# A change to a kernel

A Trainium2 kernel in raw Bass. Each change is traced through the code before it is run; then its result is given, and at the end why.

## The inputs

From the reference program:

~~~python
kernel_name = 'mk_adaln_ffn_d1_seqx_r4_2280d0'
~~~

The reference program's inputs, by name, type and shape:

~~~text
x: float32 [64, 64, 512]
cond_2048: float32 [64, 512]
L0_cond_coupling: float32 [512, 512]
L0_cond_bias: float32 [512]
L0_ffn_gate_w: float32 [8, 512]
L0_ffn_gate_bias: float32 [8]
L0_ffn_shared_gw: float32 [1408, 512]
L0_ffn_shared_dw: float32 [512, 704]
L0_ffn_up_w: float32 [8, 704, 512]
L0_ffn_down_w: float32 [8, 512, 352]
~~~

## The kernel

This version passes the check below. Parts that the changes do not touch are left out, as marked.

~~~python
from contextlib import ExitStack
import numpy as np
import concourse.bass as bass
from concourse import mybir
F32 = mybir.dt.float32
F16 = mybir.dt.float16
I32 = mybir.dt.int32
ACT = mybir.ActivationFunctionType
ALU = mybir.AluOpType
AXIS = mybir.AxisListType
P = 128
B, T, N = 64, 64, 512
NC = N // P
E = 8
H = 352
TOKENS = B * T
TILES = TOKENS // P
STEPS = P // B
STAGES = 4
GS = STEPS * STAGES
UP = NC * 2 * H
HK = [(k, min(P, H - k)) for k in range(0, H, P)]
WC = UP + len(HK) * N
DT, EPS, ALPHA, BETA, CLAMP = 0.01, 0.08, 0.7, 0.8, 20.0
STEP = [DT / 2, DT / 2, DT, DT / 6]
SW = 2.0 ** 8
SX = 2.0 ** 11
ST = 2.0 ** 15
SH = 2.0 ** 4
ROW = N + 1 + E
IOW = 16 * -(-ROW // 16)
REGION = TOKENS + P
NO_ROWS = E * REGION
TAGS = 4
SLOTS = (TOKENS * 2 + E * (P - 1)) // P + 1
GROUPS = (2,) * 16
FIRST_OF = [sum(GROUPS[:g]) for g in range(len(GROUPS) + 1)]
GM = max(GROUPS)
assert FIRST_OF[-1] == TILES
def full_tiles(tiles):
    return -(-(2 * P * tiles - E * (P - 1)) // P)
def group_of(tile):
    return sum(first <= tile for first in FIRST_OF[1:])
def listed_groups(n):
    return sum(first < n - 1 for first in FIRST_OF[1:])
FIRST = NC + 1
PIECES = [(2 * H, P)] * NC + [(N, hn) for _, hn in HK]
PIECE_AT = [2 * sum(cols for cols, _ in PIECES[:n]) for n in range(len(PIECES))]
W16 = 2 * WC
AHEAD = 3 * 4 * H
PER = len(PIECES)
NP = (E + 2) * PER
BY_POOL = [n % PER >= (NC if n < 2 * PER else PER // 2) for n in range(NP)]
HI_AT = {1: [0], 2: [1], 3: [2], 4: [3], 5: [4, 5], 6: [6], 7: [7, 8], 8: [9, 10], 9: [11], 10: [12], 11: [13]}
for n in range(2 * PER, NP):
    HI_AT.setdefault(12 + (n - 2 * PER) * 50 // (NP - 2 * PER), []).append(n)
LO_AT = {g + 1: at for g, at in HI_AT.items()}
LOAD_AT = {}
# ... lines 59 to 62 left out
XFIRST_TILE = max(LO_AT) // GS + 1
ROUTE_FIRST = [((), (), (), (), ()),
# ... lines 65 to 71 left out
ROUTE_SECOND = [((), (), (), (25,), (26,)),
# ... lines 73 to 79 left out
ROUTE_LAST = [((), (), (), (), ()),
# ... lines 81 to 87 left out
NROUTE, ENTER = 44, 33
def route_of(tile):
    if tile == TILES:
        return len(GROUPS) - 1, ROUTE_LAST
    if tile in FIRST_OF[1:]:
        return group_of(tile - 1), ROUTE_FIRST
    if tile - 1 in FIRST_OF[1:]:
        return group_of(tile - 2), ROUTE_SECOND
    return None
# ... lines 97 to 101 left out
XTILE = X_AT.index(2)
assert all(X_AT[XTILE:])
XFIRST = X0[TILES + 1]
JOBS0 = [0, 0]
JOB_OF = []
for n in range(1, TILES + 1):
    JOB_OF += [JOBS0[n] + 2 + x for x in range(X_AT[n])]
    JOBS0.append(JOBS0[n] + 2 + X_AT[n])
JOB_OF += [JOBS0[TILES + 1] + x for x in range(SLOTS - XFIRST)]
class Pos:
    def __init__(self, tile, jobs=None, xjobs=None):
        self.tile = tile
        self.jobs0 = JOBS0[tile] if jobs is None else jobs
        self.x0 = X0[tile] if xjobs is None else xjobs
    def tiles(self, per, off=0, local=0):
        return per * (self.tile + off) + local
    def jobs(self, j):
        return self.jobs0 + j
    def xjobs(self, x, per=1, local=0):
        return per * (self.x0 + x) + local
ENDING = Pos(TILES)
def tail_pos(it):
    return Pos(TILES + 1, JOBS0[TILES + 1] + 2 * it, XFIRST + 2 * it)
NTAIL = (SLOTS - XFIRST) // 2
assert SLOTS % 2 == 0
def build(nc, drive, cond, rows, coupling, bias, gate, gate_bias, up, down, out, xs):
    with ExitStack() as ctx:
        def sb(name, shape, dt=F32):
            return ctx.enter_context(nc.sbuf_tensor(name, shape, dt))
        def pb(name, shape, dt=F32):
            return ctx.enter_context(nc.psum_tensor(name, shape, dt))
# ... lines 133 to 145 left out
        th = sb("th", [P, 2, NC, B], F16)
        drv = [sb(f"drv{i}", [P, NC, B]) for i in range(STEPS)]
        qp = sb("qp", [P, 2, NC, P], F16)
        hid = sb("hid", [P, H])
        ht = sb("ht", [P, 2, len(HK), P], F16)
        io = sb("io", [P, 2, GM, IOW])
        res = sb("res", [P, N])
# ... lines 153 to 171 left out
        idx = sb("idx", [P, 2, 2, GM], I32)
        fill_idx = r["o1"][:, 0:E].bitcast(I32)
        todo = sb("todo", [1, 2 * SLOTS], I32)
        tok = [sb(f"tok{i}", [P, 1], I32) for i in range(TAGS)]
        ws = [cols[:, 6 + i:7 + i] for i in range(TAGS)]
        ps_rk = pb("ps_rk", [P, NC, B])
        ps_g = pb("ps_g", [P, 512])
        ps_u = pb("ps_u", [P, 512])
        ps_t = pb("ps_t", [P, len(HK), P])
        ps_y = pb("ps_y", [P, N])
        ps_l = pb("ps_l", [P, 512])
        ps_n = pb("ps_n", [P, 512])
        tanh_bank = pb("tanh", [P, 2, NC, B])
        tanh, cube = tanh_bank[:, 0], tanh_bank[:, 1]
        RANK, TOTAL, LIST = 0, GM * E, GM * E + E
        names = ("blank cond_in consts_in consts set_up zeroed bias_rdy "
# ... lines 188 to 190 left out
                 "tanh_rdy th_rdy tl_rdy sq_rdy rk_mm cubic_rdy base_rdy next_raw q_rdy "
                 "v_rdy w_rdy p_rdy p0_rdy half_base ref_rdy ref2_rdy z_rdy third_rdy drv_in0 drv_in1 d_rdy "
                 "qsum psum1 psum3 psum3a psum4 qh_rdy qp_rdy "
                 "up_mm sg_rdy h_rdy ht_mm hth_rdy hts_rdy y_mm lg_mm sc_rdy route "
                 "chosen_rdy rank_mm idx_rdy list_rdy list_mm todo_rdy "
                 "rows_rdy tags_rdy sending sent10 sent11 sent20 sent21 stored res_in res_rdy "
                 "x_t_in0 x_t_in1 tag_in0 tag_in1 tag_in2 tag_in3 y_rdy y_free fill_rdy fill_in filled_up").split()
        s = {n: ctx.enter_context(nc.semaphore(n)) for n in names}
        first_buf = [half.bitcast(F32) for half in late]
        def all_sent(eng, groups):
            for odd in range(2):
                tiles = sum(GROUPS[odd:groups:2])
                if tiles:
                    eng.wait_ge(s[f"sent1{odd}"], 16 * tiles)
                    eng.wait_ge(s[f"sent2{odd}"], 16 * tiles)
        def p_ready(eng, pos, i):
            k, st = i % STAGES, i // STAGES
            if k == 0:
                eng.wait_ge(s["p0_rdy"], pos.tiles(STEPS, 0, st + 1))
            else:
                eng.wait_ge(s["p_rdy"], pos.tiles(3 * STEPS, 0, 3 * st + k))
        def piece(n):
            e, k = divmod(n, PER)
            cols, pp = PIECES[k]
            at = e * W16 + PIECE_AT[k]
            raw = arena[0:pp, at + AHEAD:at + AHEAD + 2 * cols].bitcast(F32)
            return raw, arena[0:pp, at:at + cols], arena[0:pp, at + cols:at + 2 * cols]
        def up_load(eng, e):
            at = e * W16 + AHEAD
            eng.dma_start(arena[:, at:at + 2 * UP].bitcast(F32), up[e - 2 if e >= 2 else E + e]).then_inc(s[f"w_up{e}"], 16)
        def down_load(eng, e):
            if e == E + 1:
                eng.wait_ge(s["w_lo"], FIRST)
            for k, (h0, hn) in enumerate(HK):
                eng.dma_start(piece(e * PER + NC + k)[0], down[e - 2 if e >= 2 else E + e, h0:h0 + hn, :]).then_inc(
                    s[f"w_down{e}"], 16)
        def split_until(eng, n):
            eng.wait_ge(s["w_lo"], FIRST + n - sum(BY_POOL[:n]))
            if sum(BY_POOL[:n]):
                eng.wait_ge(s["w_lo_pool"], sum(BY_POOL[:n]))
        def piece_hi(eng, n):
            raw, hi, _ = piece(n)
            e, k = divmod(n, PER)
            if k == 0:
                eng.wait_ge(s[f"w_up{e}"], 16)
            if k == NC:
                eng.wait_ge(s[f"w_down{e}"], 16 * len(HK))
            split_until(eng, max(n - 2, 0))
            eng.activation(hi, raw, ACT.Copy, scale=SW).then_inc(s["w_hi"], 1)
        def piece_scaled(eng, n):
            raw, _, _ = piece(n)
            eng.activation(raw, raw, ACT.Copy, scale=SW).then_inc(s["w_scaled"], 1)
        def piece_lo(eng, n):
            raw, hi, lo = piece(n)
            if BY_POOL[n]:
                eng.wait_ge(s["w_scaled"], sum(BY_POOL[:n + 1]))
                eng.tensor_tensor(lo, raw, hi, ALU.subtract).then_inc(s["w_lo_pool"], 1)
                return
            eng.wait_ge(s["w_hi"], FIRST + n + 1)
            eng.scalar_tensor_tensor(lo, raw, SW, hi, ALU.mult, ALU.subtract).then_inc(s["w_lo"], 1)
        first_buf = first_buf + [qp[:].rearrange("p a b c -> p (a b c)").bitcast(F32), hid[:]]
        first_pieces = [(coupling[:, k, :], N, cw[:, 0, k, :], cw[:, 1, k, :]) for k in range(NC)]
        first_pieces.append((gate, NC * E, gw[:, 0].rearrange("p a b -> p (a b)"), gw[:, 1].rearrange("p a b -> p (a b)")))
        block = ctx.enter_context(nc.Block())
        @block.sync
        def _(sp):
            sp.dma_start(q[0][:], cond).then_inc(s["cond_in"], 16)
            for n, (src, cols, _, _) in enumerate(first_pieces):
                sp.dma_start(first_buf[n][:, 0:cols], src).then_inc(s[f"w_in{n}"], 16)
            sp.dma_start(bias_sb[:], bias).then_inc(s["consts_in"], 16)
            sp.dma_start(gb[:], gate_bias.rearrange("(a n) -> a n", a=1).to_broadcast([P, E])).then_inc(s["consts_in"], 16)
# ... lines 262 to 270 left out
            def drive_in(pos, st):
                t = pos.tiles(STEPS, 0, st + STEPS)
                sp.wait_ge(s["qsum"], pos.tiles(3 * STEPS, 0, 3 * st + 2))
                sp.dma_start(drv[st][:], drive[t]).then_inc(s[f"drv_in{st}"], 16)
            def expert_rows_in(pos, x, row):
                slot = pos.xjobs(x)
                if slot >= 2:
                    sp.wait_ge(s["up_mm"], JOB_OF[slot - 2] + 1)
                sp.dma_start_transpose(x_t[slot % 2][:], xs[bass.ds(row, P), 0:N].bitcast(F16)).then_inc(
                    s[f"x_t_in{slot % 2}"], 16)
            def expert_tags_in(pos, x, row, e):
                slot = pos.xjobs(x)
                if slot >= TAGS:
                    sp.wait_ge(s["y_free"], 16 * (slot - TAGS + 1))
                tag_in = s[f"tag_in{slot % TAGS}"]
                sp.dma_start(tok[slot % TAGS][:].bitcast(F32), xs[bass.ds(row, P), N:N + 1],
                             allow_slow_non_contiguous=True).then_inc(tag_in, 16)
                sp.dma_start(ws[slot % TAGS], xs[bass.ds(row, P), bass.ds(e + (N + 1), 1)],
                             allow_slow_non_contiguous=True).then_inc(tag_in, 16)
            def rows_of_state(pos):
                g = group_of(pos.tile - 1)
                j = pos.tile - 1 - FIRST_OF[g]
                sp.wait_ge(s["qp_rdy"], pos.tiles(STEPS))
                if g >= 2 and j == 0:
                    sp.wait_ge(s[f"sent1{g % 2}"], 16 * sum(GROUPS[g % 2:g:2]))
                    sp.wait_ge(s[f"sent2{g % 2}"], 16 * sum(GROUPS[g % 2:g:2]))
                sp.dma_start_transpose(io[:, g % 2, j, 0:N].bitcast(F16).rearrange("p (c n) -> p c n", n=P),
                                       qp[:].rearrange("p a k t -> p (a k t)")).then_inc(s["rows_rdy"], 16)
            def listed(pos, x0, x1, off, most):
                at, n = pos.xjobs(x0, 1, off), x1 - x0
                _, found = nc.values_load_multi_w_load_instructions(
                    todo[0:1, at:at + n],
                    engines=[mybir.EngineType.SP], min_val=0, max_val=most)
                return dict(zip(range(x0, x1), found))
            def rows_of(pos, x0, x1):
                return listed(pos, x0, x1, 0, NO_ROWS)
            def experts_of(pos, x0, x1):
                return listed(pos, x0, x1, SLOTS, E - 1)
            def residual_in(pos):
                r0 = pos.tiles(P, -1)
                sp.wait_ge(s["stored"], pos.tiles(16))
                sp.dma_start(res[:], rows[r0:r0 + P, :]).then_inc(s["res_in"], 16)
            def result_out(pos):
                r0 = pos.tiles(P, -1)
                sp.wait_ge(s["res_rdy"], pos.tiles(1))
                sp.dma_start(out[r0:r0 + P, :], res[:]).then_inc(s["stored"], 16)
            def tile_part(pos, chain, ffn, experts, last=False):
                if ffn:
                    rows_of_state(pos)
                if experts:
                    listed_now = listed_groups(pos.tile)
                    sp.wait_ge(s["todo_rdy"], listed_now)
                    row = rows_of(pos, 0, 3 if last else 2)
                    all_sent(sp, listed_now)
                    expert_rows_in(pos, 0, row[0])
                    e = experts_of(pos, 0, 3 if last else 2)
                for i in range(GS):
                    if pos.tiles(GS, 0, i) in LOAD_AT:
                        e, is_up = LOAD_AT[pos.tiles(GS, 0, i)]
                        (up_load if is_up else down_load)(sp, e + 2)
                    if ffn and i == 1:
                        residual_in(pos)
                    if chain and i == 3:
                        drive_in(pos, 0)
                    if experts and i == 3:
                        expert_rows_in(pos, 1, row[1])
                        expert_tags_in(pos, 0, row[0], e[0])
                    if ffn and i == 6:
                        result_out(pos)
                    if chain and i == 7:
                        drive_in(pos, 1)
                    if experts and i == 7:
                        expert_tags_in(pos, 1, row[1], e[1])
                    if last and i == 6:
                        all_sent(sp, len(GROUPS))
                        sp.dma_start(io[:, 0, 0, 0:ROW], xs[NO_ROWS:NO_ROWS + P, :]).then_inc(s["fill_in"], 16)
                    if last and i == 7:
                        expert_rows_in(pos, 2, row[2])
                return (row[2], e[2]) if last else None
# ... lines 350 to 353 left out
                    split_until(sp, NP)
                tile_part(Pos(n), n < TILES - 1, n > 0, X_AT[n] > 0)
            third_job = tile_part(ENDING, False, True, True, True)
            sp.wait_ge(s["todo_rdy"], len(GROUPS))
            pos = tail_pos(0)
            expert_rows_in(pos, 1, rows_of(pos, 1, 2)[1])
            expert_tags_in(pos, 0, *third_job)
            sp.wait_ge(s["filled_up"], 16 * E)
            sp.wait_ge(s["todo_rdy"], len(GROUPS) + 1)
            for it in range(1, NTAIL):
                pos = tail_pos(it)
# ... lines 365 to 374 left out
        def _(pool):
# ... lines 376 to 427 left out
            def send_rows(g, j):
                pool.wait_ge(s["rows_rdy"], 16 * (FIRST_OF[g] + j + 1))
                pool.wait_ge(s["tags_rdy"], g + 1)
                pool.wait_ge(s["idx_rdy"], g + 1)
                pool.sem_inc(s["sending"], 1)
                for a in range(2):
                    pool.indirect_dma_start(
                        out=xs[:, :], out_offset=bass.IndirectOffsetOnAxis(ap=idx[:, g % 2, a, j:j + 1], axis=0),
                        in_=io[:, g % 2, j, 0:ROW], in_offset=None).then_inc(s[f"sent{a + 1}{g % 2}"], 16)
            def fill_up(experts):
                for e in experts:
                    pool.indirect_dma_start(
                        out=xs[:, :], out_offset=bass.IndirectOffsetOnAxis(ap=fill_idx[:, e:e + 1], axis=0),
                        in_=io[:, 0, 0, 0:ROW], in_offset=None).then_inc(s["filled_up"], 16)
            def add_result(pos, x):
                if pos.x0 + x > 0:
                    pool.wait_ge(s["y_free"], pos.xjobs(x, 16, 0))
                pool.wait_ge(s["y_rdy"], pos.xjobs(x, 1, 1))
                pool.sem_inc(s["sending"], 1)
                pool.indirect_dma_start(
                    out=out[:, :], out_offset=bass.IndirectOffsetOnAxis(ap=tok[pos.xjobs(x) % TAGS][:, 0:1], axis=0),
                    in_=y[pos.xjobs(x) % 2][:], in_offset=None, compute_op=ALU.add).then_inc(s["y_free"], 16)
            def tile_part(pos, chain, before):
                for i in range(GS):
                    if chain:
                        stage(pos, i)
                    for n in LO_AT.get(pos.tiles(GS, 0, i), ()):
                        if BY_POOL[n]:
                            piece_lo(pool, n)
                    if before and i == 0:
                        pool.wait_ge(s["stored"], pos.tiles(16))
                        add_result(pos, -2)
                    if before and i == 2:
                        add_result(pos, -1)
                    if chain and pos.tile - 1 in FIRST_OF[1:] and i in (2, 4):
                        send_rows(group_of(pos.tile - 2), i // 2 - 1)
                    if not chain and i in (5, 6):
                        send_rows(len(GROUPS) - 1, i - 5)
                    if not chain and i == 7:
                        pool.wait_ge(s["fill_in"], 16)
                        pool.wait_ge(s["fill_rdy"], 1)
                        fill_up(range(E // 2))
# ... lines 470 to 482 left out
        def _(act):
# ... lines 484 to 497 left out
            def velocity(pos, i):
                g, k = pos.tiles(GS, 0, i), i % STAGES
                act.wait_ge(s["v_rdy"], g + 1)
                act.activation(vel[:], vel[:], ACT.Copy, scale=STEP[k] * EPS * BETA).then_inc(s["w_rdy"], 1)
            def third(pos, st):
                act.wait_ge(s["z_rdy"], pos.tiles(STEPS, 0, st + 1))
                act.activation(drv[st][:], drv[st][:], ACT.Copy, scale=1.0 / 3.0).then_inc(s["third_rdy"], 1)
            tanh_of(Pos(0), 0)
            for n, (_, cols, hi, _) in enumerate(first_pieces):
                act.wait_ge(s[f"w_in{n}"], 16)
                act.activation(hi, first_buf[n][:, 0:cols], ACT.Copy, scale=SW).then_inc(s["w_hi"], 1)
            def gate_of(pos, j):
                act.wait_ge(s["up_mm"], pos.jobs(j) + 1)
                act.activation(hid[:], ps_g[:, 0:H], ACT.Silu, scale=1.0 / (SW * SX)).then_inc(s["sg_rdy"], 1)
            def hidden_lead(pos, j):
                act.wait_ge(s["ht_mm"], pos.jobs(j) + 1)
                act.activation(ht[:, 0], ps_t[:], ACT.Copy).then_inc(s["hth_rdy"], 1)
            def scores(pos):
                g = group_of(pos.tile - 1)
                m = GROUPS[g] * E
                act.wait_ge(s["lg_mm"], pos.tiles(1))
                act.activation(r["z"][:, 0:m], ps_l[:, 0:m], ACT.Copy, scale=1.0 / (SW * SX))
                act.activation(r["zt"][:, 0:m], ps_l[:, 0:m], ACT.Silu, scale=1.0 / (SW * SX))
                act.activation(r["sc"][:, 0:m], ps_l[:, 0:m], ACT.Tanh, scale=0.5 / (SW * SX)).then_inc(s["sc_rdy"], 1)
            def weighted(pos, x, j):
                act.wait_ge(s["y_mm"], pos.jobs(j) + 1)
                slot = pos.xjobs(x)
                act.wait_ge(s[f"tag_in{slot % TAGS}"], 32 * (slot // TAGS + 1))
                if slot >= 2:
                    act.wait_ge(s["y_free"], 16 * (slot - 1))
                act.activation(y[slot % 2][:], ps_y[:], ACT.Identity, scale=ws[slot % TAGS]).then_inc(s["y_rdy"], 1)
            def tile_part(pos, chain, ffn, experts, before):
                for i in range(GS):
                    if chain and i % STAGES:
                        velocity(pos, i)
                    if before and i == 0:
                        hidden_lead(pos, -1)
                    if ffn and i in (1, 3):
                        gate_of(pos, i // 2)
                    if experts and i in (5, 7):
                        gate_of(pos, i // 2)
                    if ffn and i in (2, 4):
                        hidden_lead(pos, i // 2 - 1)
                    if experts and i == 6:
                        hidden_lead(pos, 2)
                    if chain and i % STAGES == 0:
                        velocity(pos, i)
                    for n in HI_AT.get(pos.tiles(GS, 0, i), ()):
                        piece_hi(act, n)
                    if chain:
                        tanh_of(pos, i + 1)
                        for n in HI_AT.get(pos.tiles(GS, 0, i), ()):
                            if BY_POOL[n]:
                                piece_scaled(act, n)
                        if i % STAGES == 1:
                            third(pos, i // STAGES)
                        if i % STAGES == STAGES - 1:
                            st = i // STAGES
                            if ffn and st == 0:
                                act.wait_ge(s["rows_rdy"], pos.tiles(16))
                            act.activation(qp[:, 0, :, st * B:(st + 1) * B], q[0][:], ACT.Copy,
                                           scale=SX).then_inc(s["qh_rdy"], 1)
                    if pos.tile in FIRST_OF[1:] and i == 0:
                        scores(pos)
                    if before and i == 1:
                        weighted(pos, -1, -1)
                    if experts and i == 7:
                        weighted(pos, 0, 2)
            def tail_part(pos):
                for x in range(2):
                    gate_of(pos, x)
                    weighted(pos, x - 1, x - 1)
                    hidden_lead(pos, x)
            for n in range(TILES + 1):
                if n == 1:
                    act.wait_ge(s["stored"], 16)
                tile_part(Pos(n), n < TILES, n > 0, X_AT[n] > 0, n > 0 and X_AT[n - 1] > 0)
            pos = tail_pos(0)
            hidden_lead(pos, -1)
            for it in range(NTAIL):
                tail_part(tail_pos(it))
            weighted(Pos(0, JOBS0[TILES + 1] + 2 * NTAIL, SLOTS), -1, -1)
        @block.vector
        def _(dve):
# ... lines 582 to 594 left out
            def next_tile(pos):
                return Pos(pos.tile + 1)
            def drive_of(pos, st):
                dve.wait_ge(s[f"drv_in{st}"], pos.tiles(16, 0, 16))
                stt(drv[st][:], drv[st][:], DT / 2, bias_sb[:].rearrange("p (c o) -> p c o", o=1).to_broadcast([P, NC, B]),
                    ALU.mult, ALU.add).then_inc(s["d_rdy"], 1)
# ... lines 601 to 629 left out
            def next_state(pos, i):
                k, st = i % STAGES, i // STAGES
                g, t = pos.tiles(GS, 0, i), pos.tiles(STEPS, 0, st)
                if k == 2:
                    dve.wait_ge(s["v_rdy"], g + 1)
                    dve.wait_ge(s["qsum"], 3 * t + 1)
                dve.wait_ge(s["base_rdy"], g + 1)
                dve.wait_ge(s["rk_mm"], g + 1)
                if k == 3:
                    stt(base[:], ps_rk[:], STEP[k] / (SW * ST), base[:], ALU.mult, ALU.add).then_inc(s["next_raw"], 1)
                    dve.wait_ge(s["next_raw"], t + 1)
                    dve.tensor_scalar(q[0][:], base[:], -CLAMP, CLAMP, ALU.max, ALU.min).then_inc(s["q_rdy"], 1)
                else:
                    stt(q[k + 1][:], ps_rk[:], STEP[k] / (SW * ST), base[:], ALU.mult, ALU.add).then_inc(s["q_rdy"], 1)
# ... lines 644 to 659 left out
            def tanh_rest(pos, i):
                dve.wait_ge(s["sq_rdy"], pos.tiles(GS, 0, i + 2))
                stt(th[:, 1], tanh, ST, th[:, 0], ALU.mult, ALU.subtract).then_inc(s["tl_rdy"], 1)
            def state_rest(pos, st, off=0):
                cols = slice(st * B, (st + 1) * B)
                dve.wait_ge(s["qh_rdy"], pos.tiles(STEPS, off, st + 1))
                stt(qp[:, 1, :, cols], q[0][:], SX, qp[:, 0, :, cols], ALU.mult, ALU.subtract).then_inc(s["qp_rdy"], 1)
            def end_of_tile(pos):
                state_rest(pos, STEPS - 1, -1)
                if pos.tile - 2 in FIRST_OF[1:]:
                    list_out(listed_groups(pos.tile))
            def routing(g, numbers, skipped=0):
# ... lines 672 to 675 left out
                def by_tile(t):
                    return t.rearrange("p (a e) -> p a e", e=E)
                def of_token(t):
                    return t[:, 0:m].rearrange("p (a o) -> p a o", o=1).to_broadcast([P, m, E])
                def of_expert(t):
                    return t[:].rearrange("p (o e) -> p o e", o=1).to_broadcast([P, m, E])
                for n in numbers:
# ... lines 683 to 772 left out
                    if n == 43:
                        ins = stt(code[:], fresh[:], float(P), code[:], ALU.mult, ALU.add)
                    ins.then_inc(s["route"], 1)
                    if n == NROUTE - 1:
                        tt(lst, lst, lv, ALU.add).then_inc(s["list_rdy"], 1)
            def list_out(nth):
                dve.wait_ge(s["list_mm"], nth)
                dve.tensor_copy(todo[:], ps_n[0:1, LIST:LIST + 2 * SLOTS]).then_inc(s["todo_rdy"], 1)
            def hidden(pos, j):
                dve.wait_ge(s["sg_rdy"], pos.jobs(j) + 1)
                stt(hid[:], ps_u[:, 0:H], SH / (SW * SX), hid[:], ALU.mult, ALU.mult).then_inc(s["h_rdy"], 1)
            def hidden_rest(pos, j):
                dve.wait_ge(s["hth_rdy"], pos.jobs(j) + 1)
                tt(ht[:, 1], ps_t[:], ht[:, 0], ALU.subtract).then_inc(s["hts_rdy"], 1)
            def shared_out(pos):
                dve.wait_ge(s["y_mm"], pos.jobs(1) + 1)
                dve.wait_ge(s["res_in"], pos.tiles(16))
                stt(res[:], ps_y[:], 1.0 / (SW * SH), res[:], ALU.mult, ALU.add).then_inc(s["res_rdy"], 1)
            def tile_part(pos, chain, ffn, experts, before, more):
                g, table = route_of(pos.tile) or (0, ROUTE_LAST)
                routed = route_of(pos.tile) is not None
                for i in range(GS):
                    if chain:
                        base_of(pos, i, ffn)
                    else:
                        if i == 0:
                            end_of_tile(pos)
                        for at in table[i][:2]:
                            routing(g, at)
                    if chain and i == STAGES:
                        state_rest(pos, 0)
                    if ffn and i == 3 or experts and i == 7:
                        hidden(pos, i // 2)
                    if routed:
                        routing(g, table[i][2])
                    if ffn and i == 6:
                        shared_out(pos)
                    if chain:
                        next_state(pos, i)
                    if routed:
                        routing(g, table[i][3])
                    if chain:
                        sums(pos, i)
                        if i == 0:
                            drive_of(pos, 1)
                        if i == STAGES and more:
                            drive_of(next_tile(pos), 0)
                    if ffn and i == 1 or experts and i == 5:
                        hidden(pos, i // 2)
                    for n in LO_AT.get(pos.tiles(GS, 0, i), ()):
                        if not BY_POOL[n]:
                            piece_lo(dve, n)
                    if before and i == 0:
                        hidden_rest(pos, -1)
                    if ffn and i in (2, 4):
                        hidden_rest(pos, i // 2 - 1)
                    if experts and i == 6:
                        hidden_rest(pos, 2)
                    if chain:
                        tanh_rest(pos, i)
                    if routed:
                        routing(g, table[i][4])
                    if not chain and i == 5:
                        dve.tensor_scalar(fill_idx[:], count[:], slots_of, None, ALU.add).then_inc(s["fill_rdy"], 1)
            def tail_part(pos, flush=False):
                for x in range(2):
                    if flush and x == 1:
                        dve.wait_ge(s[f"x_t_in{(XFIRST + 1) % 2}"], 16 * ((XFIRST + 1) // 2 + 1))
                        list_out(len(GROUPS) + 1)
                    hidden(pos, x)
                    hidden_rest(pos, x)
            dve.wait_ge(s["set_up"], 1)
            drive_of(Pos(0), 0)
            for n in range(TILES + 1):
# ... lines 847 to 849 left out
                          n > 0 and X_AT[n - 1] > 0, n < TILES - 1)
            list_out(len(GROUPS))
            pos = tail_pos(0)
            hidden_rest(pos, -1)
            dve.wait_ge(s["todo_rdy"], len(GROUPS))
            dve.tensor_scalar(fresh[:], rem[:], 0.5, None, ALU.is_ge).then_inc(s["route"], 1)
            routing(len(GROUPS), range(ENTER, NROUTE), ENTER - 1)
            tail_part(pos, True)
# ... lines 858 to 860 left out
        def _(pe):
# ... lines 862 to 875 left out
            PAIRS = ((0, 0), (0, 1), (1, 0))
            def router(pos):
                at = (pos.tile - 1 - FIRST_OF[group_of(pos.tile - 1)]) * E
                pe.wait_ge(s["qp_rdy"], pos.tiles(STEPS))
                for k in range(NC):
                    for a, b in PAIRS:
                        last = mm(ps_l[:, at:at + E], qp[:, a, k], gw[:, b, k], start=k == 0 and a == b,
                                  stop=k == NC - 1 and a == 1)
                last.then_inc(s["lg_mm"], 1)
            def up_of(pos, j, x, weights):
                for k in range(NC):
                    for a, b in PAIRS:
                        for half, ps in enumerate((ps_g, ps_u)):
                            last = mm(ps[:, 0:H], x[:, a, k], weights(P, b, (2 * k + half) * H, H),
                                      start=k == 0 and a == b, stop=k == NC - 1 and a == 1)
                last.then_inc(s["up_mm"], 1)
            def turn_of(pos, j):
                pe.wait_ge(s["h_rdy"], pos.jobs(j) + 1)
                for k, (h0, hn) in enumerate(HK):
                    last = pe.transpose(ps_t[0:hn, k], hid[:, h0:h0 + hn], ident[:])
                last.then_inc(s["ht_mm"], 1)
            def down_of(pos, j, weights, first=True, final=True):
                pe.wait_ge(s["hts_rdy"], pos.jobs(j) + 1)
                for k, (_, hn) in enumerate(HK):
                    for a, b in PAIRS:
                        last = mm(ps_y[:], ht[0:hn, a, k], weights(hn, b, UP + k * N, N),
                                  start=first and k == 0 and a == b, stop=final and k == len(HK) - 1 and a == 1)
                last.then_inc(s["y_mm"], 1)
            def w_at(b, c):
                if c < UP:
                    k, at = divmod(c, 2 * H)
                    return PIECE_AT[k] + b * 2 * H + at
                return PIECE_AT[NC + (c - UP) // N] + b * N
            def shared(a):
                return lambda pp, b, c, n: w[0:pp, a, w_at(b, c):w_at(b, c) + n]
            def expert(e):
                return lambda pp, b, c, n: w[0:pp, 2:][0:pp, bass.ds(e, 1), w_at(b, c):w_at(b, c) + n].rearrange("p o c -> p (o c)")
            def expert_up(pos, x, j, e):
                slot = pos.xjobs(x)
                pe.wait_ge(s[f"x_t_in{slot % 2}"], 16 * (slot // 2 + 1))
                up_of(pos, j, x_t[slot % 2][:].rearrange("p (a b) c -> p a b c", a=2), expert(e))
            def ranks(g):
                m = GROUPS[g]
                pe.wait_ge(s["tags_rdy"], g + 1)
                for back in range(m):
                    mm(ps_n[:, RANK + back * E:RANK + m * E], (ones if back else upper)[:], chosen[:, 0:(m - back) * E],
                       start=back == 0, stop=back == m - 1)
                for j in range(m):
                    last = mm(ps_n[:, TOTAL:TOTAL + E], ones[:], chosen[:, j * E:(j + 1) * E], start=j == 0, stop=j == m - 1)
                last.then_inc(s["rank_mm"], 1)
            def list_row(nth):
                pe.wait_ge(s["list_rdy"], nth)
                for c in range(2):
                    last = mm(ps_n[0:1, LIST + c * SLOTS:LIST + (c + 1) * SLOTS], lst[:, c:c + 1], ident[:, 0:SLOTS],
                              start=True, stop=True)
                last.then_inc(s["list_mm"], 1)
            def experts_of(pos, x0, x1=2):
                at, n = pos.xjobs(x0, 1, SLOTS), x1 - x0
                _, found = nc.values_load_multi_w_load_instructions(
                    todo[0:1, at:at + n],
                    engines=[mybir.EngineType.PE], min_val=0, max_val=E - 1)
                return dict(zip(range(x0, x1), found))
            def tile_part(pos, chain, ffn, experts, before, last=False):
                for i in range(GS):
                    if chain:
                        chain_of(pos, i)
                    if ffn and i == 0:
                        if listed_groups(pos.tile):
                            pe.wait_ge(s["todo_rdy"], listed_groups(pos.tile))
                        if pos.tile == 1:
                            split_until(pe, NC)
                        router(pos)
                        up_of(pos, 0, qp, shared(0))
                        if experts:
                            e = experts_of(pos, -1 if before else 0, 3 if last else 2)
                    if ffn and i == 1:
                        if before:
                            pe.wait_ge(s["y_rdy"], pos.xjobs(-1))
                            down_of(pos, -1, expert(e[-1]))
                        turn_of(pos, 0)
                    if ffn and i == 2:
                        if pos.tile == 1:
                            split_until(pe, PER + NC)
                        up_of(pos, 1, qp, shared(1))
                    if ffn and i == 3:
                        if before:
                            pe.wait_ge(s["y_rdy"], pos.xjobs(0))
                        if pos.tile == 1:
                            split_until(pe, PER)
                        down_of(pos, 0, shared(0), final=False)
                        turn_of(pos, 1)
                    if last and i == 3:
                        ranks(group_of(pos.tile - 1))
                    if experts and i == 4:
                        expert_up(pos, 0, 2, e[0])
                    if ffn and i == 5:
                        if pos.tile == 1:
                            split_until(pe, 2 * PER)
                        down_of(pos, 1, shared(1), first=False)
                    if experts and i == 5:
                        turn_of(pos, 2)
                    if experts and i == 6:
                        expert_up(pos, 1, 3, e[1])
                    if experts and i == 7:
                        pe.wait_ge(s["res_rdy"], pos.tiles(1))
                        down_of(pos, 2, expert(e[0]))
                        turn_of(pos, 3)
                    if chain and i == 6 and pos.tile - 1 in FIRST_OF[1:]:
                        list_row(group_of(pos.tile - 2) + 1)
                    if chain and i == 7 and pos.tile in FIRST_OF[1:]:
                        ranks(group_of(pos.tile - 1))
                    if last and i == 7:
                        list_row(group_of(pos.tile - 1) + 1)
                return e if last else None
            def tail_part(pos, e):
                for x in range(2):
                    expert_up(pos, x, x, e[x])
                    pe.wait_ge(s["y_rdy"], pos.xjobs(x - 1))
                    down_of(pos, x - 1, expert(e[x - 1]))
                    turn_of(pos, x)
# ... lines 996 to 1024 left out
def kernel(x, cond_2048, L0_cond_coupling, L0_cond_bias, L0_ffn_gate_w, L0_ffn_gate_bias, L0_ffn_shared_gw,
# ... lines 1026 to 1028 left out
    def split(a, n):
        return np.ascontiguousarray(a.reshape(n, P, -1).transpose(1, 0, 2))
# ... lines 1031 to 1036 left out
        half = slice(i * H, (i + 1) * H)
# ... lines 1038 to 1051 left out
    aps = [nc.dram_tensor(n, a.shape, F32, kind="ExternalInput").ap() for n, a in arrays.items()]
    out = nc.dram_tensor("result", (TOKENS + P, N), F32, kind="ExternalOutput").ap()
    xs = nc.dram_tensor("expert_rows", (NO_ROWS + P, ROW), F32, kind="Internal").ap()
# ... lines 1055 to 1058 left out
~~~

## The check

Each version is built for the chip and then run in the instruction-level simulator with its race detector on. The run must end, and the outputs must be finite and agree with the reference within bounds. A version can fail by a data race, a semaphore race, a deadlock, NaN or inf, wrong values, a read of memory that it has not written, or a refusal by the build. The simulator fills memory that was never written with NaN and refuses most reads of bytes that still belong to an earlier tile. The race detector takes semaphore waits and drains, with what follows from them, as order. Queue order serves between TensorE's matmuls and transposes, except in the row-tile case below; on another engine it does not order a compute instruction's write after an earlier compute instruction's read, whatever the distance. It also counts as data races, when nothing orders them, two engines on one PSUM bank and 32-partition quadrant, reads included; two matmuls from different row tiles of one tiling mode into one bank and quadrant; and two Pool instructions in which different Q7 cores both read or both write the same 16 partitions, the cores being counted from each operand's start partition. A wait on an engine's compute instruction covers its earlier compute instructions. Most reads of SBUF or PSUM bytes last written under another tensor's name are refused, padding included.

## Change 1, to the kernel above

~~~diff
--- before.py
+++ after.py
@@ -108,6 +108,8 @@
     JOB_OF += [JOBS0[n] + 2 + x for x in range(X_AT[n])]
     JOBS0.append(JOBS0[n] + 2 + X_AT[n])
 JOB_OF += [JOBS0[TILES + 1] + x for x in range(SLOTS - XFIRST)]
+TURNED = JOBS0[TILES + 1]
+assert TURNED % 2 == 0
 class Pos:
     def __init__(self, tile, jobs=None, xjobs=None):
         self.tile = tile
@@ -146,7 +148,9 @@
         th = sb("th", [P, 2, NC, B], F16)
         drv = [sb(f"drv{i}", [P, NC, B]) for i in range(STEPS)]
         qp = sb("qp", [P, 2, NC, P], F16)
-        hid = sb("hid", [P, H])
+        halves = [sb(f"halves{i}", [P, 2, len(HK) * P], F16) for i in range(2)]
+        gate_out = [half[:].rearrange("p a h -> p (a h)")[:, 0:2 * H].bitcast(F32) for half in halves]
+        hid = gate_out[0]
         ht = sb("ht", [P, 2, len(HK), P], F16)
         io = sb("io", [P, 2, GM, IOW])
         res = sb("res", [P, N])
@@ -172,7 +176,8 @@
         idx = sb("idx", [P, 2, 2, GM], I32)
         fill_idx = r["o1"][:, 0:E].bitcast(I32)
         todo = sb("todo", [1, 2 * SLOTS], I32)
-        tok = [sb(f"tok{i}", [P, 1], I32) for i in range(TAGS)]
+        toks = sb("toks", [P, TAGS], I32)
+        tok = [toks[:, i:i + 1] for i in range(TAGS)]
         ws = [cols[:, 6 + i:7 + i] for i in range(TAGS)]
         ps_rk = pb("ps_rk", [P, NC, B])
         ps_g = pb("ps_g", [P, 512])
@@ -181,6 +186,8 @@
         ps_y = pb("ps_y", [P, N])
         ps_l = pb("ps_l", [P, 512])
         ps_n = pb("ps_n", [P, 512])
+        padded = ps_t[:].rearrange("p k t -> p (k t)")
+        prod = padded[:, 0:H]
         tanh_bank = pb("tanh", [P, 2, NC, B])
         tanh, cube = tanh_bank[:, 0], tanh_bank[:, 1]
         RANK, TOTAL, LIST = 0, GM * E, GM * E + E
@@ -191,7 +198,7 @@
                  "tanh_rdy th_rdy tl_rdy sq_rdy rk_mm cubic_rdy base_rdy next_raw q_rdy "
                  "v_rdy w_rdy p_rdy p0_rdy half_base ref_rdy ref2_rdy z_rdy third_rdy drv_in0 drv_in1 d_rdy "
                  "qsum psum1 psum3 psum3a psum4 qh_rdy qp_rdy "
-                 "up_mm sg_rdy h_rdy ht_mm hth_rdy hts_rdy y_mm lg_mm sc_rdy route "
+                 "up_mm sg_rdy h_rdy ht_in ht_mm hth_rdy hts_rdy y_mm lg_mm sc_rdy route "
                  "chosen_rdy rank_mm idx_rdy list_rdy list_mm todo_rdy "
                  "rows_rdy tags_rdy sending sent10 sent11 sent20 sent21 stored res_in res_rdy "
                  "x_t_in0 x_t_in1 tag_in0 tag_in1 tag_in2 tag_in3 y_rdy y_free fill_rdy fill_in filled_up").split()
@@ -248,7 +255,7 @@
                 return
             eng.wait_ge(s["w_hi"], FIRST + n + 1)
             eng.scalar_tensor_tensor(lo, raw, SW, hi, ALU.mult, ALU.subtract).then_inc(s["w_lo"], 1)
-        first_buf = first_buf + [qp[:].rearrange("p a b c -> p (a b c)").bitcast(F32), hid[:]]
+        first_buf = first_buf + [qp[:].rearrange("p a b c -> p (a b c)").bitcast(F32), hid]
         first_pieces = [(coupling[:, k, :], N, cw[:, 0, k, :], cw[:, 1, k, :]) for k in range(NC)]
         first_pieces.append((gate, NC * E, gw[:, 0].rearrange("p a b -> p (a b)"), gw[:, 1].rearrange("p a b -> p (a b)")))
         block = ctx.enter_context(nc.Block())
@@ -283,7 +290,7 @@
                 if slot >= TAGS:
                     sp.wait_ge(s["y_free"], 16 * (slot - TAGS + 1))
                 tag_in = s[f"tag_in{slot % TAGS}"]
-                sp.dma_start(tok[slot % TAGS][:].bitcast(F32), xs[bass.ds(row, P), N:N + 1],
+                sp.dma_start(tok[slot % TAGS].bitcast(F32), xs[bass.ds(row, P), N:N + 1],
                              allow_slow_non_contiguous=True).then_inc(tag_in, 16)
                 sp.dma_start(ws[slot % TAGS], xs[bass.ds(row, P), bass.ds(e + (N + 1), 1)],
                              allow_slow_non_contiguous=True).then_inc(tag_in, 16)
@@ -306,6 +313,13 @@
                 return listed(pos, x0, x1, 0, NO_ROWS)
             def experts_of(pos, x0, x1):
                 return listed(pos, x0, x1, SLOTS, E - 1)
+            def halves_turned(pos, j):
+                n = pos.jobs(j)
+                sp.wait_ge(s["hts_rdy"], n + 1)
+                if n:
+                    sp.wait_ge(s["y_mm"], n)
+                sp.dma_start_transpose(ht[:].rearrange("p a k t -> p (a k) t"),
+                                       halves[n % 2][:].rearrange("p a h -> p (a h)")).then_inc(s["ht_in"], 16)
             def residual_in(pos):
                 r0 = pos.tiles(P, -1)
                 sp.wait_ge(s["stored"], pos.tiles(16))
@@ -315,6 +329,8 @@
                 sp.wait_ge(s["res_rdy"], pos.tiles(1))
                 sp.dma_start(out[r0:r0 + P, :], res[:]).then_inc(s["stored"], 16)
             def tile_part(pos, chain, ffn, experts, last=False):
+                if pos.tile > XTILE:
+                    halves_turned(pos, -1)
                 if ffn:
                     rows_of_state(pos)
                 if experts:
@@ -330,6 +346,10 @@
                         (up_load if is_up else down_load)(sp, e + 2)
                     if ffn and i == 1:
                         residual_in(pos)
+                    if ffn and i in (2, 4):
+                        halves_turned(pos, i // 2 - 1)
+                    if experts and i == 6:
+                        halves_turned(pos, 2)
                     if chain and i == 3:
                         drive_in(pos, 0)
                     if experts and i == 3:
@@ -354,8 +374,9 @@
                     split_until(sp, NP)
                 tile_part(Pos(n), n < TILES - 1, n > 0, X_AT[n] > 0)
             third_job = tile_part(ENDING, False, True, True, True)
+            pos = tail_pos(0)
+            halves_turned(pos, -1)
             sp.wait_ge(s["todo_rdy"], len(GROUPS))
-            pos = tail_pos(0)
             expert_rows_in(pos, 1, rows_of(pos, 1, 2)[1])
             expert_tags_in(pos, 0, *third_job)
             sp.wait_ge(s["filled_up"], 16 * E)
@@ -445,7 +466,7 @@
                 pool.wait_ge(s["y_rdy"], pos.xjobs(x, 1, 1))
                 pool.sem_inc(s["sending"], 1)
                 pool.indirect_dma_start(
-                    out=out[:, :], out_offset=bass.IndirectOffsetOnAxis(ap=tok[pos.xjobs(x) % TAGS][:, 0:1], axis=0),
+                    out=out[:, :], out_offset=bass.IndirectOffsetOnAxis(ap=tok[pos.xjobs(x) % TAGS], axis=0),
                     in_=y[pos.xjobs(x) % 2][:], in_offset=None, compute_op=ALU.add).then_inc(s["y_free"], 16)
             def tile_part(pos, chain, before):
                 for i in range(GS):
@@ -507,10 +528,19 @@
                 act.wait_ge(s[f"w_in{n}"], 16)
                 act.activation(hi, first_buf[n][:, 0:cols], ACT.Copy, scale=SW).then_inc(s["w_hi"], 1)
             def gate_of(pos, j):
-                act.wait_ge(s["up_mm"], pos.jobs(j) + 1)
-                act.activation(hid[:], ps_g[:, 0:H], ACT.Silu, scale=1.0 / (SW * SX)).then_inc(s["sg_rdy"], 1)
+                n = pos.jobs(j)
+                act.wait_ge(s["up_mm"], n + 1)
+                if pos.tile > TILES:
+                    act.wait_ge(s["ht_in"], 16 * (TURNED - 1))
+                elif n >= 2:
+                    act.wait_ge(s["ht_in"], 16 * (n - 1))
+                act.activation(hid if pos.tile > TILES else gate_out[n % 2], ps_g[:, 0:H], ACT.Silu, scale=1.0 / (SW * SX)).then_inc(s["sg_rdy"], 1)
             def hidden_lead(pos, j):
-                act.wait_ge(s["ht_mm"], pos.jobs(j) + 1)
+                n = pos.jobs(j)
+                act.wait_ge(s["h_rdy"], n + 1)
+                act.activation(halves[n % 2][:, 0], padded, ACT.Copy).then_inc(s["hth_rdy"], 1)
+            def turned_lead(pos, j):
+                act.wait_ge(s["ht_mm"], pos.jobs(j) - TURNED + 1)
                 act.activation(ht[:, 0], ps_t[:], ACT.Copy).then_inc(s["hth_rdy"], 1)
             def scores(pos):
                 g = group_of(pos.tile - 1)
@@ -530,16 +560,12 @@
                 for i in range(GS):
                     if chain and i % STAGES:
                         velocity(pos, i)
-                    if before and i == 0:
-                        hidden_lead(pos, -1)
                     if ffn and i in (1, 3):
                         gate_of(pos, i // 2)
                     if experts and i in (5, 7):
                         gate_of(pos, i // 2)
-                    if ffn and i in (2, 4):
-                        hidden_lead(pos, i // 2 - 1)
-                    if experts and i == 6:
-                        hidden_lead(pos, 2)
+                    if ffn and i == 3 or experts and i == 7:
+                        hidden_lead(pos, i // 2)
                     if chain and i % STAGES == 0:
                         velocity(pos, i)
                     for n in HI_AT.get(pos.tiles(GS, 0, i), ()):
@@ -557,6 +583,8 @@
                                 act.wait_ge(s["rows_rdy"], pos.tiles(16))
                             act.activation(qp[:, 0, :, st * B:(st + 1) * B], q[0][:], ACT.Copy,
                                            scale=SX).then_inc(s["qh_rdy"], 1)
+                    if ffn and i == 1 or experts and i == 5:
+                        hidden_lead(pos, i // 2)
                     if pos.tile in FIRST_OF[1:] and i == 0:
                         scores(pos)
                     if before and i == 1:
@@ -567,13 +595,11 @@
                 for x in range(2):
                     gate_of(pos, x)
                     weighted(pos, x - 1, x - 1)
-                    hidden_lead(pos, x)
+                    turned_lead(pos, x)
             for n in range(TILES + 1):
                 if n == 1:
                     act.wait_ge(s["stored"], 16)
                 tile_part(Pos(n), n < TILES, n > 0, X_AT[n] > 0, n > 0 and X_AT[n - 1] > 0)
-            pos = tail_pos(0)
-            hidden_lead(pos, -1)
             for it in range(NTAIL):
                 tail_part(tail_pos(it))
             weighted(Pos(0, JOBS0[TILES + 1] + 2 * NTAIL, SLOTS), -1, -1)
@@ -780,8 +806,14 @@
                 dve.tensor_copy(todo[:], ps_n[0:1, LIST:LIST + 2 * SLOTS]).then_inc(s["todo_rdy"], 1)
             def hidden(pos, j):
                 dve.wait_ge(s["sg_rdy"], pos.jobs(j) + 1)
-                stt(hid[:], ps_u[:, 0:H], SH / (SW * SX), hid[:], ALU.mult, ALU.mult).then_inc(s["h_rdy"], 1)
+                last = pos.tile > TILES
+                stt(hid if last else prod, ps_u[:, 0:H], SH / (SW * SX), hid if last else gate_out[pos.jobs(j) % 2],
+                    ALU.mult, ALU.mult).then_inc(s["h_rdy"], 1)
             def hidden_rest(pos, j):
+                n = pos.jobs(j)
+                dve.wait_ge(s["hth_rdy"], n + 1)
+                tt(halves[n % 2][:, 1], padded, halves[n % 2][:, 0], ALU.subtract).then_inc(s["hts_rdy"], 1)
+            def turned_rest(pos, j):
                 dve.wait_ge(s["hth_rdy"], pos.jobs(j) + 1)
                 tt(ht[:, 1], ps_t[:], ht[:, 0], ALU.subtract).then_inc(s["hts_rdy"], 1)
             def shared_out(pos):
@@ -807,6 +839,8 @@
                         routing(g, table[i][2])
                     if ffn and i == 6:
                         shared_out(pos)
+                    if ffn and i == 2 or experts and i == 6:
+                        hidden_rest(pos, i // 2 - 1)
                     if chain:
                         next_state(pos, i)
                     if routed:
@@ -822,12 +856,8 @@
                     for n in LO_AT.get(pos.tiles(GS, 0, i), ()):
                         if not BY_POOL[n]:
                             piece_lo(dve, n)
-                    if before and i == 0:
-                        hidden_rest(pos, -1)
-                    if ffn and i in (2, 4):
-                        hidden_rest(pos, i // 2 - 1)
-                    if experts and i == 6:
-                        hidden_rest(pos, 2)
+                    if ffn and i == 3 or experts and i == 7:
+                        hidden_rest(pos, i // 2)
                     if chain:
                         tanh_rest(pos, i)
                     if routed:
@@ -840,7 +870,7 @@
                         dve.wait_ge(s[f"x_t_in{(XFIRST + 1) % 2}"], 16 * ((XFIRST + 1) // 2 + 1))
                         list_out(len(GROUPS) + 1)
                     hidden(pos, x)
-                    hidden_rest(pos, x)
+                    turned_rest(pos, x)
             dve.wait_ge(s["set_up"], 1)
             drive_of(Pos(0), 0)
             for n in range(TILES + 1):
@@ -850,7 +880,6 @@
                           n > 0 and X_AT[n - 1] > 0, n < TILES - 1)
             list_out(len(GROUPS))
             pos = tail_pos(0)
-            hidden_rest(pos, -1)
             dve.wait_ge(s["todo_rdy"], len(GROUPS))
             dve.tensor_scalar(fresh[:], rem[:], 0.5, None, ALU.is_ge).then_inc(s["route"], 1)
             routing(len(GROUPS), range(ENTER, NROUTE), ENTER - 1)
@@ -883,6 +912,8 @@
                                   stop=k == NC - 1 and a == 1)
                 last.then_inc(s["lg_mm"], 1)
             def up_of(pos, j, x, weights):
+                if pos.jobs(j):
+                    pe.wait_ge(s["h_rdy"], pos.jobs(j))
                 for k in range(NC):
                     for a, b in PAIRS:
                         for half, ps in enumerate((ps_g, ps_u)):
@@ -895,7 +926,11 @@
                     last = pe.transpose(ps_t[0:hn, k], hid[:, h0:h0 + hn], ident[:])
                 last.then_inc(s["ht_mm"], 1)
             def down_of(pos, j, weights, first=True, final=True):
-                pe.wait_ge(s["hts_rdy"], pos.jobs(j) + 1)
+                n = pos.jobs(j)
+                if n < TURNED:
+                    pe.wait_ge(s["ht_in"], 16 * (n + 1))
+                else:
+                    pe.wait_ge(s["hts_rdy"], n + 1)
                 for k, (_, hn) in enumerate(HK):
                     for a, b in PAIRS:
                         last = mm(ps_y[:], ht[0:hn, a, k], weights(hn, b, UP + k * N, N),
@@ -952,7 +987,6 @@
                         if before:
                             pe.wait_ge(s["y_rdy"], pos.xjobs(-1))
                             down_of(pos, -1, expert(e[-1]))
-                        turn_of(pos, 0)
                     if ffn and i == 2:
                         if pos.tile == 1:
                             split_until(pe, PER + NC)
@@ -963,7 +997,6 @@
                         if pos.tile == 1:
                             split_until(pe, PER)
                         down_of(pos, 0, shared(0), final=False)
-                        turn_of(pos, 1)
                     if last and i == 3:
                         ranks(group_of(pos.tile - 1))
                     if experts and i == 4:
@@ -972,14 +1005,11 @@
                         if pos.tile == 1:
                             split_until(pe, 2 * PER)
                         down_of(pos, 1, shared(1), first=False)
-                    if experts and i == 5:
-                        turn_of(pos, 2)
                     if experts and i == 6:
                         expert_up(pos, 1, 3, e[1])
                     if experts and i == 7:
                         pe.wait_ge(s["res_rdy"], pos.tiles(1))
                         down_of(pos, 2, expert(e[0]))
-                        turn_of(pos, 3)
                     if chain and i == 6 and pos.tile - 1 in FIRST_OF[1:]:
                         list_row(group_of(pos.tile - 2) + 1)
                     if chain and i == 7 and pos.tile in FIRST_OF[1:]:
~~~

### Trace

1. Hunks in order.
 - `TURNED = JOBS0[TILES + 1]`, asserted even.
 - `hid` becomes `gate_out[0]`, an fp32 view of the new `halves[i]` [P, 2, 384] F16, two of them.
 - The four `tok` tensors become columns of `toks`.
 - `padded` (384 columns) and `prod` (352) are views of `ps_t`.
 - New semaphore `ht_in`; `hid` in `first_buf`; `tok` uses on SP and Pool.
 - SP gains `halves_turned` at i 2, 4, 6, at the next tile's top and in the tail.
 - ACT: `gate_of` waits, `hidden_lead` rewritten and moved, `turned_lead` for the tail.
 - DVE: `hidden` writes `prod`, `hidden_rest` moved, `turned_rest` added.
 - PE: `up_of` waits `h_rdy`, `down_of` waits `ht_in`, `turn_of` removed from the tiles.

2. Layout. A `halves` row is 2*384*2 = 1536 bytes. `gate_out` covers bytes 0..1407, half 0 covers 0..767, half 1 covers 768..1535. So half 0 and half 1 both overwrite the gate output. `hidden_lead` waits `h_rdy` n+1, after `hidden` read `gate_out`; `hidden_rest` waits `hth_rdy`, which follows that same `h_rdy`. Both overwrites are ordered. The bytes belong to one tensor name.

3. Operands. `hidden` has inputs `ps_u` (PSUM) and `gate_out` (SBUF), output fp32 in PSUM; `hidden_rest` has `padded` and an SBUF half. The Trainium skill's PSUM page allows one VectorE tensor input from PSUM and 4-byte writes there; both rules hold.

4. Transposed shape. Source [128, 768] F16, destination `(a k) t`, 6 blocks of 128. Block a*3+k puts hidden column k*128+p on partition p, with tokens along t. `down_of` reads `ht[0:hn, a, k]`, the same meaning as before. For k=2 only 96 partitions are read, so the padding columns 352..383 never reach a matmul. All transposes issue from SP, hence one stream.

5. Are columns 352..383 of `padded` initialised? `prod` writes 0..351 only. The old `hidden_lead` read `ps_t[:]` whole, although transposes wrote only 96 partitions of block 2, so some setup write exists among the left-out lines. Whether it covers partitions 0..95 of those columns is not printed. This stays an open risk, not a shown fault.

6. `ht_in` counts. Job n waits `hts_rdy` n+1 and `y_mm` n. The matmul of job n-1 waited `ht_in` 16*n, so transpose n issues only after transpose n-1 has finished: no mixed increments in flight. For n=0, 1, 2 the matmul thresholds are 16, 32, 48. `y_mm` n also orders the `ht` overwrite after the previous reader.

7. Reuse of `halves`. `gate_of(n)` waits 16*(n-1): transposes 0..n-2 are done, and n-2 uses the same buffer. Jobs 0 and 1 take fresh buffers, except that buffer 0 starts as the gate-weight staging area, as `hid` did. In the tail, 16*(TURNED-1) covers job TURNED-2, in buffer 0 because TURNED is even; job TURNED-1 uses buffer 1. That overlap closes.

8. `ps_t` conflicts. ACT order is gate 0, lead 0 (i=1), gate 1, lead 1 (i=3), gate 2, lead 2 (i=5), gate 3, lead 3 (i=7). `hidden(n+1)` waits `sg_rdy`, whose instruction follows lead n, so the ACT read ends before the DVE write.

9. Does DVE's own read in `hidden_rest(n)` precede its write in `hidden(n+1)`? Queue order does not count. Rest 0 is placed before `next_state` at i=2; gate 1 on ACT comes after `tanh_of(3)`, which consumes the state that `next_state` signals by `q_rdy`. Its wait is left out, but the state must arrive. Rest 1 at i=3 is followed by `next_state` at i=4 before hidden 2; rest 2 precedes `next_state` at i=6, before hidden 3; rest 3 precedes the next tile's `next_state` at i=0. The same order holds in every chained tile.

10. The ending tile has no chain. There hidden 1 waits through gate 1 only on transpose n-2, and PE's up 1 precedes down 0. Order for rest 0 must come from routing instructions between them; their waits and the `ROUTE_LAST` rows are left out. No printed line shows a race there; no printed line closes it either.

11. `ps_g` and `ps_u`. `up_of(n)` waits `h_rdy` n, so `hidden(n-1)` has read `ps_u`, and it had waited for the gate's read of `ps_g`. This replaces the order that the removed `turn_of` gave. For `qp`, ACT's write at i=3 follows gate 1, which waited for up 1's matmuls.

12. `ps_y`. `down_of` now goes through `ht_in`, which SP issues after `hts_rdy`, so earlier DVE reads stay covered. The `y_rdy` and `res_rdy` waits remain.

13. Deadlock, middle tile. SP top: transpose of the previous job 3 needs DVE rest 3 and PE down 2, both at the previous i=7; down 2 needs transpose 2, already issued at i=6. SP i=2 needs rest 0 (ACT lead 0, end of i=1) and down of job -1 (PE i=1, fed by SP top). SP i=4 needs down 0, fed by i=2. SP i=6 needs down 1, fed by i=4, and rest 2, which follows `shared_out`; that waits for down 1 too, and `res_in` came at i=1. `result_out` follows. Each edge points backwards. Gate 0 needs transpose 2 of the previous tile; gate 1 needs transpose 3, issued at the top.

14. Ending and tail. At i=6 SP issues transpose 2 before `all_sent`, so down 2 is not held by Pool. Tail transpose TURNED-1 is issued before the `todo_rdy` wait. PE's first tail `down_of(-1)` has n = TURNED-1 and waits 16*TURNED; later ones wait `hts_rdy`. `ht_mm` restarts from zero, and `turned_lead` subtracts TURNED. Its write of `ht` follows down -1, earlier on PE than turn 0. Leads and rests for -1 are removed from the tail because i=7 of the ending does them.

15. `toks`: columns 4 bytes apart, written by DMA before `tag_in`; reuse is guarded by `y_free`, unchanged. Net SBUF growth is about 1.6 KiB per partition; the total cannot be formed.

16. Forecast: no printed line gives a fault. The riskiest new access is the transpose reading `halves` against the gate's rewrite, closed by `act.wait_ge(s["ht_in"], 16 * (n - 1))`. What remains is the initial contents of the padding columns and the ending's routing waits. A pass is the likelier result.

Verdict before the run: it passes the check (chance of passing: 70 in 100).

### Result

The version passed the check. It also gave the right result on a Trainium2 chip.

## Why change 1 passed

A near version failed with a data race:

~~~text
PsumBankConflict: PSUM bank conflict (core 0): Activation READ(ps_g) and the earlier PE WRITE(ps_g) both use PSUM bank 1, partitions 0-31, and nothing orders them: the earlier instruction is PE instruction #16427 and engine Activation is only synchronized with PE instructions through #16407.
Prior Instruction I-41509 :  PE Matmult out=[dt.float32@ps_g_set:[[512, 128], [1, 352]]] in=[dt.float16@arena_set+10112:[[91264, 128], [1, 352]], dt.float16@qp_set+640:[[1024, 128], [1, 128]]] start_tensor_calc=False stop_tensor_calc=False tile_size=(128, 128) tile_position=(0, 0) 
[cut]
~~~

From that version to this one:

~~~diff
--- before.py
+++ after.py
@@ -913,4 +913,6 @@
                 last.then_inc(s["lg_mm"], 1)
             def up_of(pos, j, x, weights):
+                if pos.jobs(j):
+                    pe.wait_ge(s["h_rdy"], pos.jobs(j))
                 for k in range(NC):
                     for a, b in PAIRS:
~~~

The change removes `turn_of` from the tiles, and with it PE's `pe.wait_ge(s["h_rdy"], pos.jobs(j) + 1)` between one job's up matmuls and the next. Where no `chain_of` runs between the two jobs, as in the ending tile, PE could then start job n's matmuls into `ps_g` while ACT's `gate_of` for job n-1 still reads it. The lines

`if pos.jobs(j): pe.wait_ge(s["h_rdy"], pos.jobs(j))`

in `up_of` hold PE until `hidden` of job n-1 is done. That instruction read `ps_u` itself and had waited on `sg_rdy`, so the gate's read of `ps_g` was over too.

The near version lacks exactly these two lines. Its message names Activation READ(ps_g) against PE WRITE(ps_g), PE #16427, with Activation synchronized only through #16407. The operand offsets, `arena_set+10112` = 8704 + 1408 and `qp_set+640`, with `qp` as the stationary operand and the weights as the moving one, fit the second shared job's up matmul (likely `up_of(pos, 1, qp, shared(1))`) against the gate of job 0.

The deciding rule is in the message and in the PSUM page of the Trainium skill: two engines on one bank and quadrant must be ordered, or their accesses can meet and the chip then raises a collision. Before the change, `turn_of` gave that order.

The trace in hindsight. Step 11 decided it: it names `up_of(n) waits h_rdy n` and says that it replaces the order of the removed `turn_of`, which is the line the near version lacks. Step 16 ranked another line, the `ht_in` wait in `gate_of`, as the riskiest. One clause of step 9 is false: after the last chained tile comes the ending, which has no `next_state`, so rest 3 of that tile is not ordered by it; there `end_of_tile` raises `qp_rdy` after rest 3, `router` waits for it before up 0, and gate 0 and hidden 0 follow. Step 5 guessed at a setup write of the padding columns, and step 10 rested on routing waits that are left out; step 9 leaned on `tanh_of`, also left out. The pass settles for the simulator that the padding was readable and that the ending's order held; which unseen lines do so is not shown.

To carry over. When a change removes an instruction from PE's queue, list the wait that went with it, and check that the next matmul into the same PSUM bank still waits for the other engine's last read of it.
